# A change to a kernel

A Trainium2 kernel in raw Bass. Each change is traced through the code before it is run; then its result is given, and at the end why.

## The inputs

From the reference program:

~~~python
kernel_name = 'mk_conv_seq_d1_conv_nchw256_6c61c6'
~~~

The reference program's inputs, by name, type and shape:

~~~text
x: float32 [8, 256, 96, 96]
L0_conv_qkv_w: float32 [768, 256]
L0_conv_qkv_b: float32 [768]
L0_conv_proj_w: float32 [256, 256]
L0_conv_proj_b: float32 [256]
L0_conv_lpe_w: float32 [256, 1, 3, 3]
L0_conv_lpe_b: float32 [256]
L0_conv_lpe_scale: float32 [1]
L0_conv_rpb_table: float32 [529, 8]
L0_conv_ec_w: float32 [1, 1, 3, 3]
L0_conv_bn1_g: float32 [1]
L0_conv_bn1_b: float32 [1]
L0_conv_nl_w: float32 [1, 1]
L0_conv_nl_b: float32 [1]
L0_conv_fr_w: float32 [256, 256, 1, 1]
L0_conv_bn2_g: float32 [256]
L0_conv_bn2_b: float32 [256]
~~~

## The kernel

This version passes the check below. Parts that the changes do not touch are left out, as marked.

~~~python
import math
from contextlib import ExitStack
import numpy as np
import concourse.bass as bass
from concourse import mybir
from concourse.alu_op_type import AluOpType as ALU
ACT = mybir.ActivationFunctionType
AX = mybir.AxisListType
F32 = mybir.dt.float32
U32 = mybir.dt.uint32
C, H, W = 256, 96, 96
HEADS, WS, HD = 8, 12, 32
L = WS * WS
HL = L // 2
CT = C // 128
HG = 4
LC = 5
QN = 2 * L + 16
NS = H // WS
NP = W // (2 * WS)
NT = NP * 4
SW = WS * W
SCALE = HD ** -0.5
# ... lines 24 to 27 left out
def shape_constants():
# ... lines 29 to 33 left out
    rowsum = dct.sum(1)
    shifts = np.zeros((96, 3, 96))
    for d in range(3):
# ... lines 37 to 52 stand in the diff
def build(nc, a, out, B):
    NSTRIP = B * NS
    yscr = nc.dram_tensor("y_scratch", [B, C, HW], F32, kind="Internal").ap()
    bscr = nc.dram_tensor("bias_scratch", [L, HEADS, L], F32, kind="Internal").ap()
    x = a["x"]
    with ExitStack() as ctx:
        def sb(name, shape):
            return ctx.enter_context(nc.sbuf_tensor(name, shape, F32))
        def sem(name):
            return ctx.enter_context(nc.semaphore(name))
        wqkv = sb("wqkv", [128, CT, 3 * C])
        wproj = sb("wproj", [128, CT, C])
        negbias = sb("negbias", [128, CT, LC, L])
# ... lines 66 to 72 stand in the diff
        pb = sb("pb", [96, C])
        lw = sb("lw", [128, CT, 9])
        lb = sb("lb", [128, CT])
        mask = sb("mask", [96, B, 96])
# ... lines 77 to 79 left out
        tick = sb("tick", [128, 4])
        AH = sb("AH", [128, C * 96])
        xs = [sb(f"xs{i}", [128, CT, WS + 2, W]) for i in range(2)]
        WORKN = 18056
        work = sb("work", [128, WORKN])
        used = {}
        def carve(phase, *shape):
            n = int(np.prod(shape))
            at = used.get(phase, 0)
            used[phase] = at + n
            assert at + n <= WORKN, (phase, at + n)
            v = work[:, at:at + n]
            names = "abcd"[:len(shape)]
# ... lines 93 to 108 stand in the diff
        mrow = carve("a", WS)
        rowt = [carve("a", C) for _ in range(2)]
        wfr = carve("f", CT, C)
# ... lines 112 to 118 left out
        def upper(i):
            at = 128 * 96 + i * CT * 384
# ... lines 121 to 144 left out
        ones96 = carve("n", 96)
        NB1 = AH[0:96, 0:128 * 96].rearrange("p (k c) -> p k c", c=128)
        NF = AH[:, 128 * 96:128 * 96 + 96 * 96].rearrange("p (k l) -> p k l", l=96)
# ... lines 148 to 164 stand in the diff
        n_x = [sem(f"n_x{i}") for i in range(8)]
        f_in = [sem(f"f_in{i}") for i in range(8)]
# ... lines 167 to 173 stand in the diff
            values = [v if isinstance(v, int) else eng.snap(v) for _, v in waits]
            for value in values:
                eng.compute_val(value)
            eng.wait_ge(S["consts_in"], 16 * NCONST)
            for (which, _), value in zip(waits, values):
                eng.wait_ge(which, value)
# ... lines 180 to 196 stand in the diff
            for dst, src in (
# ... lines 198 to 204 stand in the diff
                (lb[:], a["lpe_b"]),
                (bn2[:, 0, :], a["bn2_g"]),
                (bn2[:, 1, :], a["bn2_b"]),
                (shift[0:96], a["c_shift"].rearrange("p (a b) -> p a b", a=3)),
            ):
                sy.dma_start(dst, src).then_inc(S["consts_in"], 16)
# ... lines 211 to 226 left out
            def load_strip(b, s, par, where):
                xi = x[bass.ds(b, 1)].rearrange("b (t p) h w -> p (b t) h w", p=128)
                rows = [(0, s * WS - 1, 1), (1, s * WS, WS), (WS + 1, s * WS + WS, 1)]
                for at, r0, n in rows:
                    if (where == "top" and at == 0) or (where == "bottom" and at == WS + 1):
                        src = a["c_zero"].rearrange("p (t h w) -> p t h w", t=CT, h=1)
                        n = 1
                    else:
                        src = xi[:, :, bass.ds(r0, n), :]
# ... lines 236 to 242 stand in the diff
            def image(b, last):
                with sy.Fori(1, NS // 2 - 1) as i:
# ... lines 245 to 289 left out
        def _(g):
            g.memset(negbias[:], 0.0).then_inc(S["setup_pool"], 1)
            g.memset(emap, 0.0).then_inc(S["setup_pool"], 1)
# ... lines 293 to 299 stand in the diff
                wait_apart(g, (S["n_erow"], u + 1))
                for j in range(4):
                    g.dma_start(emt[24 * j:24 * j + 24, :], erows[32 * j:32 * j + 1, :]
                                .rearrange("p (k l) -> p k l", l=96)).then_inc(S["n_emt"], 16)
# ... lines 304 to 315 left out
            g.wait_ge(S["bias_rows"], 16 * L)
            for j in range(HG):
                g.dma_start(negbias[:, :, j, :], bscr[0:128, j:j + HG + 1:HG, :]).then_inc(S["bias_in"], 16)
                g.dma_start(negbias[32 * j:32 * j + L - 128, :, HG, :],
                            bscr[128:L, j:j + HG + 1:HG, :]).then_inc(S["bias_in"], 16)
            if both < B * CT:
                with g.Fori(both, B * CT) as u:
# ... lines 323 to 329 stand in the diff
                        if p == NP:
                            wait_apart(g, (S[f"xs_in{1 - par}"], (n + par) * 24 + 48))
                        if p >= 2:
                            wait_apart(g, (S["piece"], (n * NP + p - 2) * NPC + 6))
                        for ct in range(CT):
                            last = g.tensor_copy(
                                xw[p % 2][:, ct, 0:2 * L].rearrange("p (v h w) -> p v h w", v=2, w=WS),
# ... lines 337 to 350 stand in the diff
                                        rden[t % 4].unsqueeze(2).broadcast_to([128, LC, L - 128]),
                                        ALU.mult).then_inc(S["norm_done"], 1)
                        g.tensor_tensor(sp[t % 4][:, :, L - 128:L], sp[t % 4][:, :, L - 128:L],
                                        rden[t % 4].unsqueeze(2).broadcast_to([128, LC, 128]),
                                        ALU.mult).then_inc(S["norm_done"], 1)
                    if first:
                        wait_apart(g, (S["xs_in0"], n * 24 + 48))
                        windows(0)
                        windows(1)
                        for i in range(2):
                            g.memset(q_sb[i][:, :, 2 * L:QN], 0.0).then_inc(S["q_pad"], 1)
# ... lines 362 to 380 stand in the diff
                with g.Fori(0, NCH // 2) as i:
                    for par in range(2):
# ... lines 383 to 394 left out
            for k in range(8):
                g.wait_ge(f_out[k], 16 * B)
# ... lines 397 to 413 stand in the diff
                               ACT.Copy).then_inc(S["m_cmap"], 1)
            act.wait_ge(S["m_sqrt_in"], 1)
            act.activation(sc[0:96, 12:13], sc[0:96, 11:12], ACT.Sqrt).then_inc(S["m_sqrt"], 1)
            act.wait_ge(S["m_ab"], 1)
            for b in range(B):
                act.activation(le[0:96, b, :], cmap[0:96, b, :], ACT.Relu, bias=sc[0:96, 14:15],
                               scale=sc[0:96, 13:14], accum_out=accb[0:96, b:b + 1]).then_inc(S["m_le"], 1)
            act.wait_ge(S["m_pool"], 1)
            act.activation(ngb[0:96], ps[0:96, 4, 0:B], ACT.Sigmoid, bias=sc[0:96, 3:4],
                           scale=sc[0:96, 16:17]).then_inc(S["m_ng"], 1)
            act.wait_ge(S["m_le"], B)
# ... lines 425 to 445 stand in the diff
                            o = act.activation(v_sb[p % 2][:, k - 4], ps[:, psM, 0:C + CT * HD], ACT.Copy)
                        o.then_inc(S["piece_out"], 1)
                    def exps(t):
                        for c in range(LC):
                            act.wait_ge(S["sb_ready"], n * 80 + LC * t + c + 1)
                            o = act.activation(sp[t % 4][:, c, :], sp[t % 4][:, c, :], ACT.Exp, scale=-1.0,
# ... lines 452 to 466 stand in the diff
                        for i in range(4):
                            piece_out(i)
                        exps(0)
# ... lines 470 to 492 stand in the diff
                act.wait_ge(S["image_done"], b * 4 + 4)
                def b1_out(q, par):
# ... lines 495 to 532 left out
            with act.Fori(0, B) as b:
                for k in range(8):
                    act.wait_ge(f_in[k], b * 16 + 16)
                    act.activation(fb[k], fb[k], ACT.Gelu, scale=bn2s[:, 4, k // 4:k // 4 + 1],
                                   bias=bn2s[:, 5, k // 4:k // 4 + 1]).then_inc(f_gelu[k], 1)
        @block.vector
        def _(v):
# ... lines 540 to 545 stand in the diff
                    base = u * 8
                    for kk in range(24):
                        v.wait_ge(S["n_f"], u * 24 + kk + 1)
                        v.tensor_reduce(mm[:, 0, kk:kk + 1], NF[:, 4 * kk:4 * kk + 4, :], AX.XY, ALU.max)
                        last = v.tensor_reduce(mm[:, 1, kk:kk + 1], NF[:, 4 * kk:4 * kk + 4, :], AX.XY, ALU.min)
                    last.then_inc(S["n_chain"], 1)
                    v.wait_ge(S["n_chain"], base + 1)
                    v.tensor_reduce(mx[:, 0:1], mm[:, 0, :], AX.X, ALU.max).then_inc(S["n_chain"], 1)
                    v.tensor_reduce(mx[:, 1:2], mm[:, 1, :], AX.X, ALU.min).then_inc(S["n_chain"], 1)
                    v.wait_ge(S["n_chain"], base + 2)
                    v.tensor_scalar(mx[:, 2:3], mx[:, 0:1], 1e-6, None, ALU.add).then_inc(S["n_chain"], 1)
                    v.wait_ge(S["n_chain"], base + 4)
                    v.reciprocal(mx[:, 2:3], mx[:, 2:3]).then_inc(S["n_chain"], 1)
                    v.wait_ge(S["n_chain"], base + 5)
                    v.tensor_copy(rrep, mx[:, 2:3].broadcast_to([128, 32])).then_inc(S["n_r"], 1)
                    v.wait_ge(S["n_e"], u + 1)
                    v.tensor_copy(mx[:, 3:4], ps[:, 7, 511:512]).then_inc(S["n_chain"], 1)
                    v.wait_ge(S["n_chain"], base + 6)
                    v.tensor_scalar(erows[:], ps[:, 3:8, :].rearrange("p n k -> p (n k)")[:, 0:2304], mx[:, 3:4], None,
# ... lines 565 to 571 stand in the diff
                    else:
                        v.wait_ge(S["n_chain"], base - 1)
                        v.tensor_tensor(eb, eb, emt, ALU.add).then_inc(S["n_chain"], 1)
                    v.wait_ge(S["n_chain"], base + 7)
                    v.tensor_copy(mx[:, 0:1], mx[:, 2:3]).then_inc(S["n_chain"], 1)
                    v.wait_ge(S["n_chain"], base + 8)
# ... lines 578 to 583 left out
            v.tensor_scalar(esum[:], esum[:], 1.0 / C, None, ALU.mult).then_inc(S["n_ec"], 1)
# ... lines 585 to 615 left out
            v.tensor_tensor(mask[:], le[0:96], ngb[0:96].unsqueeze(2).broadcast_to([96, B, 96]),
                            ALU.mult).then_inc(S["m_done"], 1)
            v.wait_ge(S["bias_in"], 16 * NBIAS)
            v.tensor_scalar(negbias[:], negbias[:], -1.0, None, ALU.mult).then_inc(S["setup_vec"], 1)
# ... lines 620 to 631 stand in the diff
                                out=sp[t % 4][:, c, :], in0=psS[c],
                                in1=negbias[:, t % 2, c, :], scale=1.0, scalar=BIG, op0=ALU.add, op1=ALU.min,
                                accum_out=mn[t % 4][:, c:c + 1]).then_inc(S["sb_ready"], 1)
                    def recip(t):
# ... lines 636 to 691 stand in the diff
                    v.wait_ge(S["f2"], b * NCH + q + 1)
                    v.tensor_copy(msb[par][0:96], ps[0:96, 2 + par, 384:388])
# ... lines 694 to 731 left out
                for ct in range(CT):
                    dst = agg[:, ct, bass.ds(b, 1), :].rearrange("p b s -> p (b s)")
# ... lines 734 to 755 left out
        def _(pe):
            def mmul(o, l, r, start=True, stop=True):
# ... lines 758 to 765 stand in the diff
                    if q >= 3:
                        pe.wait_ge(S["n_b1"], u * 32 + q - 2)
                    for i in range(4):
# ... lines 769 to 785 stand in the diff
                        mmul(ps[32 * j:32 * j + 32, 3 + n, 0:w], rrep, flat[:, 2304 * j + 512 * n:2304 * j + 512 * n + w])
# ... lines 787 to 792 stand in the diff
                                           eye[0:96, 0:96])
            last.then_inc(S["n_et"], 1)
# ... lines 795 to 802 left out
            mmul(ps[0:96, 2, 0:1], ones96[0:96], sc[0:96, 7:8]).then_inc(S["m_mean"], 1)
            pe.wait_ge(S["m_var_in"], 1)
            mmul(ps[0:96, 3, 0:1], ones96[0:96], sc[0:96, 10:11]).then_inc(S["m_var"], 1)
            pe.wait_ge(S["m_le"], B)
            mmul(ps[0:96, 4, 0:B], ones96[0:96], accb[0:96]).then_inc(S["m_pool"], 1)
# ... lines 808 to 814 stand in the diff
                        if k == 0:
                            pe.wait_ge(S["xw_ready"], n * NP + p + 1)
                        if i:
# ... lines 818 to 825 stand in the diff
                            for kt in range(CT):
                                mmul(ps[:, psM, 0:C], xp[:, kt, t0 + L - 128:t0 + L], wqkv[:, kt, 2 * C:3 * C],
                                     start=kt == 0, stop=kt == CT - 1)
                            for kt in range(CT):
                                wv = wqkv[:, kt, 2 * C:3 * C].rearrange("p (g j d) -> p g j d", g=CT, j=HG)
                                for j in range(HG):
# ... lines 832 to 914 stand in the diff
                def f1(q):
                    if q >= 2:
# ... lines 917 to 986 left out
def kernel(**inputs):
# ... lines 988 to 990 left out
    B = arrays["x"].shape[0]
# ... lines 992 to 998 left out
~~~

## The check

Each version is built for the chip and then run in the instruction-level simulator with its race detector on. The run must end, and the outputs must be finite and agree with the reference within bounds. A version can fail by a data race, a semaphore race, a deadlock, NaN or inf, wrong values, a read of memory that it has not written, or a refusal by the build. The simulator fills memory that was never written with NaN and refuses most reads of bytes that still belong to an earlier tile.

## Change 1, to the kernel above

~~~diff
--- before.py
+++ after.py
@@ -37,16 +37,12 @@
         for y in range(96):
             if 0 <= y + d - 1 < 96:
                 shifts[y + d - 1, d, y] = 1
-    blocks = np.zeros((128, HG, 32))
-    for j in range(HG):
-        blocks[32 * j:32 * j + 32, j] = 1
     f = lambda a: np.ascontiguousarray(a, np.float32)
     return {
         "c_dct": f(np.concatenate([dct, rowsum[:, None]], 1)),
         "c_mean": f(np.repeat(rowsum[:, None] / (96 * 96), 96, 1)),
         "c_inv": f(inv),
         "c_shift": f(shifts.reshape(96, 288)),
-        "c_block": f(blocks.reshape(128, 128)),
         "c_eye": f(np.eye(128)),
         "c_zero": f(np.zeros((128, CT * W))),
     }
@@ -66,7 +62,6 @@
         dct = sb("dct", [96, 97])
         meanm = sb("meanm", [96, 96])
         inv = sb("inv", [96, 96])
-        block1 = sb("block1", [128, HG, 32])
         eye = sb("eye", [128, 128])
         qb = sb("qb", [128, 6])
         nqb = sb("nqb", [128, CT])
@@ -93,16 +88,18 @@
             return v if len(shape) == 1 else v.rearrange(
                 f"p ({' '.join(names)}) -> p {' '.join(names)}", **dict(zip(names[1:], shape[1:])))
         A = AH[0:96, :].rearrange("p (c h) -> p c h", h=96)
-        xw = [carve("a", CT, 2 * L) for _ in range(2)]
+        xwin = carve("a", 2, CT, 2 * L)
+        xw = [xwin[:, i] for i in range(2)]
         q_sb = [carve("a", CT, QN) for _ in range(2)]
         k_sb = [carve("a", CT, 2 * L) for _ in range(2)]
         v_sb = [carve("a", 2, C + CT * HD) for _ in range(2)]
-        qbd = [carve("a", HG, 32) for _ in range(2)]
         sp = [carve("a", LC, L) for _ in range(4)]
         pt = [carve("a", HG + 1, L) for _ in range(2)]
         rest = [carve("a", LC, 32) for _ in range(4)]
-        ostrip = carve("a", CT, WS, W)
-        lpe = carve("a", CT, WS, W)
+        ostrip = [carve("a", CT, WS, W) for _ in range(2)]
+        HS = WS // 2
+        lpe = [carve("a", CT, HS, W) for _ in range(2)]
+        lpe_end = xwin.rearrange("p i t n -> p (i t n)").rearrange("p (t h w) -> p t h w", t=CT, h=HS)
         mn = [carve("a", LC) for _ in range(4)]
         den = [carve("a", LC) for _ in range(4)]
         rden = [carve("a", LC) for _ in range(4)]
@@ -148,17 +145,18 @@
         ps = ctx.enter_context(nc.psum_tensor("ps", [128, 8, 512], F32))
         psS = [ps[:, c % HG, L * (c // HG):L * (c // HG) + L] for c in range(LC)]
         psT = ps[:, 4, :].rearrange("p (h q) -> p h q", h=HG)
+        psRow = 3
         psTL = ps[:, 5, 0:128]
         psTR = ps[:, 5, 128:128 + L]
         psO = ps[:, 6, 0:L]
         psM = 7
         S = {n: sem(n) for n in (
             "consts_in taps_in setup_vec setup_pool bias_rows bias_in "
-            "n_st1 n_b1 n_st2 n_f n_chain n_r n_e n_free n_erow n_emt n_et n_ec "
+            "n_st1 n_b1 n_st2 n_f n_chain n_r n_e n_erow n_emt n_et n_ec "
             "m_band m_conv m_cmap m_chain m_mean_in m_mean m_var_in m_var m_sqrt_in m_sqrt m_ab m_le m_pool "
             "m_ng m_sig m_done "
-            "wfr_in q_pad xs_in0 xs_in1 xw_ready piece piece_out qbd_ready scores sb_ready exp_done rden_ready norm_done "
-            "ptrans pt_a pt_d av o_out lpe_step row_ps row_mask a_row mrow_ready image_done "
+            "wfr_in q_pad xs_in0 xs_in1 xw_ready piece piece_out scores sb_ready exp_done rden_ready norm_done "
+            "ptrans prest pt_a pt_d av o_out lpe_step row_ps row_mask a_row mrow_ready image_done "
             "f1 b1_ready f2 abs_ready tg_ready gate_ready g_ready i1 h_ready xc_in0 xc_in1 zps z_ready yps y_ready "
             "stat y_out0 y_out1 agg_step "
             "bnf_step bnf_sqrt_in bnf_sqrt bnf_ready").split()}
@@ -167,7 +165,7 @@
         f_gelu = [sem(f"f_gelu{i}") for i in range(8)]
         f_out = [sem(f"f_out{i}") for i in range(8)]
         fb = [AH[:, 2304 * i:2304 * (i + 1)] for i in range(8)]
-        NCONST, NTAPS, NBIAS = 14, 6, 2 * HG
+        NCONST, NTAPS, NBIAS = 13, 6, 2 * HG
         def bc(v, n):
             return v.rearrange("(a n) -> a n", a=1).broadcast_to([n, v.shape[0]])
         def wait_apart(eng, *waits):
@@ -180,17 +178,24 @@
         NPC = 6
         def pieces_at(t, last):
             p, k = (t + 1) // 4 + 1, (t + 1) % 4
-            return [] if last and p >= NP else [NPC * p + i for i in ((0, 1), (2, 3), (4,), (5,))[k]]
+            return [] if last and p >= NP else [NPC * p + i for i in ((0,), (1, 2), (3,), (4, 5))[k]]
+        def row_at(t):
+            return t - 2 if 2 <= t < 8 else t - 4 if t >= 10 else None
+        def rows_before(t):
+            return sum(row_at(i) is not None for i in range(t))
+        def taps_at(t, head, last):
+            share = lambda i, n: list(range(18 * i // n, 18 * (i + 1) // n))
+            if t < 8:
+                return [] if head else [(1, k) for k in share(t, 8)]
+            if not last:
+                return [(0, k) for k in share(t - 8, 8)]
+            return [(0, k) for k in share(t - 8, 5)] if t < 13 else [(1, k) for k in share(t - 13, 3)]
         def each_strip(eng, strip):
-            with eng.Fori(0, NS - 1) as s:
-                strip(s, False)
-            strip(NS - 1, True)
-        def each_strip_by_parity(eng, strip):
+            strip(0, 0, head=True)
             with eng.Fori(0, NS // 2 - 1) as i:
-                strip(i * 2, 0, False)
-                strip(i * 2 + 1, 1, False)
-            strip(NS - 2, 0, False)
-            strip(NS - 1, 1, True)
+                strip(i * 2 + 1, 1)
+                strip(i * 2 + 2, 0)
+            strip(NS - 1, 1, last=True)
         block = ctx.enter_context(nc.Block())
         @block.sync
         def _(sy):
@@ -198,7 +203,7 @@
                 (wqkv[:], a["wqkvT"].rearrange("(t p) n -> p t n", p=128)),
                 (wproj[:], a["wprojT"].rearrange("(t p) n -> p t n", p=128)),
                 (dct[:], a["c_dct"]), (meanm[:], a["c_mean"]), (inv[:], a["c_inv"]),
-                (block1[:].rearrange("p a b -> p (a b)"), a["c_block"]), (eye[:], a["c_eye"]),
+                (eye[:], a["c_eye"]),
                 (qb[:], a["qkv_b"]),
                 (pb[:], bc(a["proj_b"], 96)),
                 (lw[:], a["lpe_w"].rearrange("(t p) n -> p t n", p=128)),
@@ -236,7 +241,7 @@
                     sy.dma_start(xs[par][:, :, at:at + n, :], src).then_inc(S[f"xs_in{par}"], 16)
             def after_strip(b, s):
                 n = b * NS + s
-                wait_apart(sy, (S["xw_ready"], n * NP - NP), (S["lpe_step"], n * 18 - 18))
+                wait_apart(sy, (S["xw_ready"], n * NP - NP), (S["lpe_step"], n * 36 - 36))
             load_strip(0, 0, 0, "top")
             load_strip(0, 1, 1, "inner")
             sy.wait_ge(S["m_done"], 1)
@@ -293,7 +298,6 @@
             g.memset(ones, 1.0).then_inc(S["setup_pool"], 1)
             g.memset(ones96[0:96], 1.0 / 96).then_inc(S["setup_pool"], 1)
             g.memset(tick[:, 3:4], 0.0).then_inc(S["setup_pool"], 1)
-            g.memset(tick[:, 0:1], 0.0).then_inc(S["n_free"], 1)
             g.wait_ge(S["setup_pool"], 5)
             tab = a["rpb_rev"]
             def sum_rows(u):
@@ -323,7 +327,7 @@
                     sum_rows(u)
             g.wait_ge(S["m_done"], 1)
             with g.Fori(0, B) as b:
-                def strip(s, par, last, first=False):
+                def strip(s, par, head=False, last=False, first=False):
                     n = b * NS + s
                     def windows(p):
                         src = xs[par if p < NP else 1 - par]
@@ -337,14 +341,6 @@
                                 src[:, ct, 1:WS + 1, 2 * WS * (p % NP):2 * WS * (p % NP + 1)]
                                 .rearrange("p h (v w) -> p v h w", v=2))
                         last.then_inc(S["xw_ready"], 1)
-                    def block_diagonal(t):
-                        p, v, hg = t // 4, t // 2 % 2, t % 2
-                        g.wait_ge(S["piece_out"], (n * NP + p) * NPC + hg + 1)
-                        if t >= 2:
-                            g.wait_ge(S["scores"], n * NT + t - 1)
-                        q = q_sb[p % 2][:, hg, L * v + 128:L * v + 160]
-                        g.tensor_tensor(qbd[t % 2], q.unsqueeze(1).broadcast_to([128, HG, 32]), block1[:],
-                                        ALU.mult).then_inc(S["qbd_ready"], 1)
                     def normalise(t):
                         g.wait_ge(S["rden_ready"], n * NT + t + 1)
                         g.tensor_tensor(rest[t % 4][:, :, 0:L - 128], sp[t % 4][:, :, 0:L - 128],
@@ -362,19 +358,15 @@
                         for i in range(4):
                             g.memset(rest[i], 0.0).then_inc(S["q_pad"], 1)
                         wait_apart(g, (S["q_pad"], b * 6 + 6))
-                        for t in range(4):
-                            block_diagonal(t)
                         normalise(0)
                         return
                     for t in range(NT):
-                        if t % 4 == 1 and not (last and t // 4 + 2 >= NP):
-                            windows(t // 4 + 2)
-                        if not (last and t + 4 >= NT):
-                            block_diagonal(t + 4)
                         if not (last and t + 1 >= NT):
                             normalise(t + 1)
-                strip(0, 0, False, first=True)
-                each_strip_by_parity(g, strip)
+                        if t % 4 == 2 and not (last and t // 4 + 2 >= NP):
+                            windows(t // 4 + 2)
+                strip(0, 0, first=True)
+                each_strip(g, strip)
                 g.wait_ge(S["norm_done"], (b * (NS * NT) + NS * NT) * 2)
                 g.tensor_tensor(tick[:, 0:1], tick[:, 3:4], tick[:, 3:4], ALU.add).then_inc(S["image_done"], 1)
                 wait_apart(g, (S["image_done"], b * 4 + 4))
@@ -397,17 +389,25 @@
         @block.scalar
         def _(act):
             act.wait_ge(S["consts_in"], 16 * NCONST)
-            with act.Fori(0, B * CT) as u:
+            def b1_half(u):
                 for q in range(32):
                     act.wait_ge(S["n_st1"], u * 32 + q + 1)
                     act.activation(NB1[:, :, 4 * q:4 * q + 4],
                                    ps[0:96, q % 3, 0:384].rearrange("p (c k) -> p k c", k=96),
                                    ACT.Copy).then_inc(S["n_b1"], 1)
+            def freq_half(u, first=False):
                 for kk in range(24):
                     act.wait_ge(S["n_st2"], u * 24 + kk + 1)
+                    if kk == 0 and not first:
+                        act.wait_ge(S["n_e"], u)
                     act.activation(NF[:, 4 * kk:4 * kk + 4, :],
                                    ps[:, 3 + kk % 4, 0:384].rearrange("p (c k) -> p c k", k=96),
                                    ACT.Abs).then_inc(S["n_f"], 1)
+            b1_half(0)
+            freq_half(0, first=True)
+            with act.Fori(1, B * CT) as u:
+                b1_half(u)
+                freq_half(u)
             act.wait_ge(S["m_conv"], 1)
             for b in range(B):
                 act.activation(cmap[0:96, b, :], ps[0:96, b // 4, 96 * (b % 4):96 * (b % 4) + 96],
@@ -425,21 +425,21 @@
             act.activation(le[0:96], le[0:96], ACT.Sigmoid, scale=-1.0, bias=1.0).then_inc(S["m_sig"], 1)
             act.wait_ge(S["m_done"], 1)
             with act.Fori(0, B) as b:
-                def strip(s, last, first=False):
+                def strip(s, par, head=False, last=False, first=False):
                     n = b * NS + s
                     def piece_out(i):
                         p, k = i // NPC, i % NPC
                         act.wait_ge(S["piece"], n * (NP * NPC) + i + 1)
-                        if k < 2:
+                        hg = k // 2
+                        if k < 4:
                             if p >= 2:
                                 act.wait_ge(S["scores"], n * NT + 4 * (p - 1))
-                            o = act.activation(q_sb[p % 2][:, k, 0:2 * L], ps[:, psM, 0:2 * L], ACT.Identity,
-                                               bias=nqb[:, k:k + 1], scale=-SCALE)
-                        elif k < 4:
-                            if p >= 2:
-                                act.wait_ge(S["scores"], n * NT + 4 * (p - 1))
-                            o = act.activation(k_sb[p % 2][:, k - 2, :], ps[:, psM, 0:2 * L], ACT.Identity,
-                                               bias=qb[:, k:k + 1])
+                        if k in (0, 2):
+                            o = act.activation(q_sb[p % 2][:, hg, 0:2 * L], ps[:, psM, 0:2 * L], ACT.Identity,
+                                               bias=nqb[:, hg:hg + 1], scale=-SCALE)
+                        elif k in (1, 3):
+                            o = act.activation(k_sb[p % 2][:, hg, :], ps[:, psM, 0:2 * L], ACT.Identity,
+                                               bias=qb[:, 2 + hg:3 + hg])
                         else:
                             if p >= 2:
                                 act.wait_ge(S["av"], n * NT + 4 * (p - 1))
@@ -452,15 +452,16 @@
                                                bias=mn[t % 4][:, c:c + 1], accum_out=den[t % 4][:, c:c + 1])
                         o.then_inc(S["exp_done"], 1)
                     def pt_out(t):
-                        act.wait_ge(S["ptrans"], n * 2 * NT + 2 * t + 2)
+                        act.wait_ge(S["ptrans"], n * NT + t + 1)
                         if t >= 2:
                             act.wait_ge(S["av"], n * NT + t - 1)
                         act.activation(pt[t % 2][:, 0:HG, 0:128], psT, ACT.Copy).then_inc(S["pt_a"], 1)
                     def o_out(t):
-                        p, v, hg = t // 4, t // 2 % 2, t % 2
+                        at, side = (t, par) if t >= 0 else (t + NT, 1 - par)
+                        p, v, hg = at // 4, at // 2 % 2, at % 2
                         w0 = 2 * WS * p + WS * v
                         act.wait_ge(S["av"], n * NT + t + 1)
-                        act.activation(ostrip[:, hg, :, w0:w0 + WS],
+                        act.activation(ostrip[side][:, hg, :, w0:w0 + WS],
                                        psO.rearrange("p (h w) -> p h w", w=WS), ACT.Identity,
                                        bias=qb[:, 4 + hg:5 + hg]).then_inc(S["o_out"], 1)
                     if first:
@@ -470,23 +471,23 @@
                         for i in range(4, 6):
                             piece_out(i)
                         exps(1)
-                        for i in range(6, 8):
-                            piece_out(i)
+                        piece_out(6)
                         return
                     for t in range(NT):
-                        if t >= 2:
+                        if not (head and t < 2):
                             o_out(t - 2)
                         if not (last and t + 2 >= NT):
                             exps(t + 2)
                         made = pieces_at(t, last)
-                        for i in made[:-1]:
+                        for i in made[:1]:
                             piece_out(i)
                         pt_out(t)
-                        for i in made[-1:]:
+                        for i in made[1:]:
                             piece_out(i)
-                    o_out(NT - 2)
-                    o_out(NT - 1)
-                strip(0, False, first=True)
+                    if last:
+                        o_out(NT - 2)
+                        o_out(NT - 1)
+                strip(0, 0, first=True)
                 each_strip(act, strip)
                 act.wait_ge(S["o_out"], b * (NS * NT) + NS * NT)
                 act.activation(tick[:, 1:2], tick[:, 3:4], ACT.Copy).then_inc(S["image_done"], 1)
@@ -540,6 +541,7 @@
             v.wait_ge(S["consts_in"], 16 * NCONST)
             v.tensor_scalar(nqb[:], qb[:, 0:CT], -SCALE, None, ALU.mult).then_inc(S["setup_vec"], 1)
             v.wait_ge(S["setup_pool"], 5)
+            v.tensor_copy(tick[:, 2:3], tick[:, 3:4]).then_inc(S["a_row"], 1)
             with v.Fori(0, B) as b:
                 for ct in range(CT):
                     u = b * CT + ct
@@ -565,7 +567,6 @@
                                     ALU.subtract).then_inc(S["n_erow"], 1)
                     v.wait_ge(S["n_emt"], u * 64 + 64)
                     v.wait_ge(S["n_erow"], u + 1)
-                    v.tensor_copy(tick[:, 2:3], tick[:, 3:4]).then_inc(S["n_free"], 1)
                     eb = esum[:, bass.ds(b, 1), :].rearrange("p b l -> p (b l)")
                     if ct == 0:
                         v.tensor_copy(eb, emt).then_inc(S["n_chain"], 1)
@@ -620,12 +621,12 @@
             v.wait_ge(S["setup_vec"], 2)
             v.wait_ge(S["m_done"], 1)
             with v.Fori(0, B) as b:
-                def strip(s, par, last, first=False):
+                def strip(s, par, head=False, last=False, first=False):
                     n = b * NS + s
                     def scores_out(t):
                         waits = [(S["scores"], n * NT + t + 1)]
                         if t >= 4:
-                            waits.append((S["ptrans"], n * (2 * NT) + 2 * (t - 3)))
+                            waits.append((S["ptrans"], n * NT + t - 3))
                         wait_apart(v, *waits)
                         for c in range(LC):
                             v.tensor_tensor_reduce(
@@ -636,56 +637,85 @@
                         v.wait_ge(S["exp_done"], n * NT + t + 1)
                         v.reciprocal(rden[t % 4], den[t % 4]).then_inc(S["rden_ready"], 1)
                     def pt_out(t):
-                        v.wait_ge(S["ptrans"], n * 2 * NT + 2 * t + 1)
-                        if t >= 2:
+                        v.wait_ge(S["prest"], n * NT + t + 1)
+                        if not head or t >= 2:
                             v.wait_ge(S["av"], n * NT + t - 1)
                         v.tensor_copy(pt[t % 2][:, 0:HG, 128:L], psTL.rearrange("p (h q) -> p h q", h=HG)
                                       [:, :, 0:L - 128]).then_inc(S["pt_d"], 1)
                         v.tensor_copy(pt[t % 2][:, HG, :], psTR).then_inc(S["pt_d"], 1)
                     taps_order = [4, 0, 1, 2, 3, 5, 6, 7, 8]
-                    def lpe_step(k):
+                    def lpe_step(half, k):
+                        m, side = (n, par) if half == 0 or last_half else (n - 1, 1 - par)
+                        dst = lpe_end if last_half else lpe[half]
                         ct, tap = k % 2, taps_order[k // 2]
                         dy, dx = tap // 3, tap % 3
-                        if k == 0:
+                        y0 = HS * half
+                        if k == 0 and half == 0:
                             v.wait_ge(S[f"xs_in{par}"], (n - par) * 24 + 48)
+                        if k == 0 and last_half:
+                            v.wait_ge(S["piece"], (n * NP + NP) * NPC)
                         if tap == 4:
-                            v.tensor_scalar(lpe[:, ct], xs[par][:, ct, 1:WS + 1, :], lw[:, ct, 4:5], lb[:, ct:ct + 1],
-                                            ALU.mult, ALU.add).then_inc(S["lpe_step"], 1)
+                            v.tensor_scalar(dst[:, ct], xs[side][:, ct, y0 + 1:y0 + 1 + HS, :], lw[:, ct, 4:5],
+                                            lb[:, ct:ct + 1], ALU.mult, ALU.add).then_inc(S["lpe_step"], 1)
                             return
-                        v.wait_ge(S["lpe_step"], n * 18 + k - 1)
+                        v.wait_ge(S["lpe_step"], m * 36 + (18 * half + k - 1))
                         w0, w1 = max(0, 1 - dx), min(W, W + 1 - dx)
-                        v.scalar_tensor_tensor(lpe[:, ct, :, w0:w1], xs[par][:, ct, dy:dy + WS, w0 + dx - 1:w1 + dx - 1],
-                                               lw[:, ct, tap:tap + 1], lpe[:, ct, :, w0:w1],
+                        v.scalar_tensor_tensor(dst[:, ct, :, w0:w1],
+                                               xs[side][:, ct, y0 + dy:y0 + dy + HS, w0 + dx - 1:w1 + dx - 1],
+                                               lw[:, ct, tap:tap + 1], dst[:, ct, :, w0:w1],
                                                ALU.mult, ALU.add).then_inc(S["lpe_step"], 1)
+                    def row_masked(m, r, bank):
+                        v.wait_ge(S["row_ps"], m * WS + r + 1)
+                        if r == 0:
+                            v.wait_ge(S["mrow_ready"], m + 1)
+                        v.scalar_tensor_tensor(rowt[r % 2][0:96], ps[0:96, bank, C:2 * C], mrow[0:96, r:r + 1], pb[:],
+                                               ALU.mult, ALU.add).then_inc(S["row_mask"], 1)
+                    def row_added(m, r, bank, y):
+                        v.wait_ge(S["row_mask"], m * WS + r + 1)
+                        v.tensor_tensor(A[:, :, bass.ds(y, 1)].rearrange("p c h -> p (c h)"), ps[0:96, bank, 0:C],
+                                        rowt[r % 2][0:96], ALU.add).then_inc(S["a_row"], 1)
+                    def mask_rows(y):
+                        v.tensor_copy(mrow[0:96], mask[:, bass.ds(b, 1), bass.ds(y, WS)]
+                                      .rearrange("p b h -> p (b h)")).then_inc(S["mrow_ready"], 1)
+                    last_half = False
                     if first:
                         for t in range(3):
                             scores_out(t)
                         recip(0)
                         recip(1)
                         return
-                    v.tensor_copy(mrow[0:96], mask[:, bass.ds(b, 1), bass.ds(s * WS, WS)]
-                                  .rearrange("p b h -> p (b h)")).then_inc(S["mrow_ready"], 1)
                     for t in range(NT):
+                        if t == 0 and not head:
+                            mask_rows(s * WS - WS)
+                        if not (head and t == 0):
+                            pt_out(t - 1)
                         if not (last and t + 3 >= NT):
                             scores_out(t + 3)
+                        steps = taps_at(t, head, last)
+                        last_half = last and t >= 13
+                        r = None if head else row_at(t)
+                        for half, k in steps[:1]:
+                            lpe_step(half, k)
+                        if r is not None:
+                            row_masked(n - 1, r, psRow)
+                        for half, k in steps[1:2]:
+                            lpe_step(half, k)
+                        if r is not None:
+                            row_added(n - 1, r, psRow, s * WS - WS + r)
                         if not (last and t + 2 >= NT):
                             recip(t + 2)
-                        pt_out(t)
-                        for k in range(18 * t // (NT - 1), 18 * (t + 1) // (NT - 1)):
-                            if k < 18:
-                                lpe_step(k)
-                    v.wait_ge(S["mrow_ready"], n + 1)
-                    for r in range(WS):
-                        v.wait_ge(S["row_ps"], n * WS + r + 1)
-                        rp = ps[0:96, r % 4, :]
-                        v.scalar_tensor_tensor(rowt[r % 2][0:96], rp[:, C:2 * C], mrow[0:96, r:r + 1], pb[:],
-                                               ALU.mult, ALU.add).then_inc(S["row_mask"], 1)
-                        v.wait_ge(S["row_mask"], n * WS + r + 1)
-                        v.tensor_tensor(A[:, :, bass.ds(s * WS + r, 1)].rearrange("p c h -> p (c h)"), rp[:, 0:C],
-                                        rowt[r % 2][0:96], ALU.add).then_inc(S["a_row"], 1)
-                    v.wait_ge(S["a_row"], n * WS + WS)
-                strip(0, 0, False, first=True)
-                each_strip_by_parity(v, strip)
+                        for half, k in steps[2:]:
+                            lpe_step(half, k)
+                    if last:
+                        pt_out(NT - 1)
+                        v.wait_ge(S["a_row"], n * WS + 1)
+                        mask_rows(s * WS)
+                        for r in range(WS):
+                            row_masked(n, r, r % 4)
+                            row_added(n, r, r % 4, s * WS + r)
+                        v.wait_ge(S["a_row"], n * WS + WS + 1)
+                strip(0, 0, first=True)
+                each_strip(v, strip)
                 v.tensor_copy(tick[:, 2:3], tick[:, 3:4]).then_inc(S["image_done"], 1)
                 v.wait_ge(S["image_done"], b * 4 + 4)
                 def centre(q, par):
@@ -758,8 +788,11 @@
                 return nc.tensor.matmul(o, l, r, start=start, stop=stop)
             pe.wait_ge(S["consts_in"], 16 * NCONST)
             pe.wait_ge(S["setup_pool"], 5)
-            with pe.Fori(0, B * CT) as u:
+            flat = NF.rearrange("p k l -> p (k l)")
+            def first_step(u, before=None):
                 for q in range(32):
+                    if q == 24 and before is not None:
+                        energy(before)
                     g = q // 4
                     if q % 4 == 0:
                         pe.wait_ge(n_x[g], u * 16 + 16)
@@ -769,17 +802,19 @@
                         last = mmul(ps[0:96, q % 3, 96 * i:96 * i + 96], xg[g][0:96, 4 * (q % 4) + i, :],
                                     dct[:, 0:96])
                     last.then_inc(S["n_st1"], 1)
+            def second_step(u, first=False):
                 pe.wait_ge(S["n_b1"], u * 32 + 32)
-                pe.wait_ge(S["n_free"], u + 1)
+                if not first:
+                    pe.wait_ge(S["n_erow"], u)
                 for kk in range(24):
                     if kk >= 4:
                         pe.wait_ge(S["n_f"], u * 24 + kk - 3)
                     for i in range(4):
                         last = mmul(ps[:, 3 + kk % 4, 96 * i:96 * i + 96], NB1[:, 4 * kk + i, :], dct[:, 0:96])
                     last.then_inc(S["n_st2"], 1)
+            def energy(u):
                 pe.wait_ge(S["n_f"], u * 24 + 24)
                 pe.wait_ge(S["n_r"], u + 1)
-                flat = NF.rearrange("p k l -> p (k l)")
                 for n in range(5):
                     w = min(512, 2304 - 512 * n)
                     for j in range(4):
@@ -787,6 +822,13 @@
                 for j in range(4):
                     last = mmul(ps[32 * j:32 * j + 32, 7, 511:512], rrep, mx[:, 1:2])
                 last.then_inc(S["n_e"], 1)
+            first_step(0)
+            second_step(0, first=True)
+            with pe.Fori(1, B * CT) as u:
+                pe.wait_ge(S["n_b1"], u * 32)
+                first_step(u, u - 1)
+                second_step(u)
+            energy(B * CT - 1)
             pe.wait_ge(S["n_ec"], 1)
             for b in range(B):
                 last = nc.tensor.transpose(ps[0:96, 4 + b // 4, 96 * (b % 4):96 * (b % 4) + 96], esum[:, b, :],
@@ -808,7 +850,7 @@
             pe.wait_ge(S["m_done"], 1)
             pe.wait_ge(S["setup_vec"], 2)
             with pe.Fori(0, B) as b:
-                def strip(s, last, first=False):
+                def strip(s, par, head=False, last=False, first=False):
                     n = b * NS + s
                     def piece(i):
                         p, k = i // NPC, i % NPC
@@ -818,8 +860,9 @@
                             pe.wait_ge(S["piece_out"], n * (NP * NPC) + i)
                         xp = xw[p % 2]
                         if k < 4:
+                            at = 128 * (2 * (k % 2) + k // 2)
                             for kt in range(CT):
-                                last = mmul(ps[:, psM, 0:2 * L], wqkv[:, kt, 128 * k:128 * k + 128], xp[:, kt, :],
+                                last = mmul(ps[:, psM, 0:2 * L], wqkv[:, kt, at:at + 128], xp[:, kt, :],
                                             start=kt == 0, stop=kt == CT - 1)
                         else:
                             t0 = L * (k - 4)
@@ -832,83 +875,114 @@
                                     last = mmul(ps[32 * j:32 * j + 32, psM, C:C + CT * HD], xp[:, kt, t0:t0 + 32],
                                                 wv[:, :, j, :], start=kt == 0, stop=kt == CT - 1)
                         last.then_inc(S["piece"], 1)
-                    def score(t):
+                    def few_scores(t):
                         p, v, hg = t // 4, t // 2 % 2, t % 2
-                        pe.wait_ge(S["qbd_ready"], n * NT + t + 1)
-                        pe.wait_ge(S["piece_out"], (n * NP + p) * NPC + 3 + hg)
+                        pe.wait_ge(S["piece_out"], (n * NP + p) * NPC + 2 * hg + 2)
                         if t >= 1:
                             pe.wait_ge(S["sb_ready"], n * 80 + LC * t)
                         for j in range(HG):
-                            mmul(psS[j], q_sb[p % 2][32 * j:32 * j + 32, hg, L * v:L * v + 128],
+                            mmul(psS[HG][32 * j:32 * j + 32],
+                                 q_sb[p % 2][32 * j:32 * j + 32, hg, L * v + 128:L * v + 160],
                                  k_sb[p % 2][32 * j:32 * j + 32, hg, L * v:L * v + L])
-                        mmul(psS[HG], qbd[t % 2].rearrange("p j i -> p (j i)"),
-                             k_sb[p % 2][:, hg, L * v:L * v + L]).then_inc(S["scores"], 1)
+                    def score(t, rows=None):
+                        p, v, hg = t // 4, t // 2 % 2, t % 2
+                        for j in range(HG):
+                            if j == psRow and rows is not None:
+                                pe.wait_ge(S["a_row"], rows)
+                            last = mmul(psS[j], q_sb[p % 2][32 * j:32 * j + 32, hg, L * v:L * v + 128],
+                                        k_sb[p % 2][32 * j:32 * j + 32, hg, L * v:L * v + L])
+                        last.then_inc(S["scores"], 1)
                     def transposes(t):
                         pe.wait_ge(S["norm_done"], n * 2 * NT + 2 * t + 2)
-                        if t >= 1:
+                        if not head or t >= 1:
+                            pe.wait_ge(S["pt_a"], n * NT + t)
                             pe.wait_ge(S["pt_d"], n * 2 * NT + 2 * t)
                         nc.tensor.transpose(psTL, sp[t % 4][:, HG, L - 128:L], eye[:])
                         nc.tensor.transpose(psTR[:, 0:128], rest[t % 4][:, 0:HG].rearrange("p h k -> p (h k)"), eye[:])
                         for j in range(HG):
+                            last = nc.tensor.transpose(psT[:, j, :], sp[t % 4][:, j, L - 128:L], eye[:])
+                        last.then_inc(S["ptrans"], 1)
+                    def few_transposes(t):
+                        for j in range(HG):
                             last = mmul(psTR[32 * j:32 * j + 32, 128:L], rest[t % 4][32 * j:32 * j + 32, HG],
                                         eye[32 * j:32 * j + 32, 32 * j:32 * j + L - 128])
-                        last.then_inc(S["ptrans"], 1)
-                        if t >= 1:
-                            pe.wait_ge(S["pt_a"], n * NT + t)
-                        for j in range(HG):
-                            last = nc.tensor.transpose(psT[:, j, :], sp[t % 4][:, j, L - 128:L], eye[:])
-                        last.then_inc(S["ptrans"], 1)
-                    def attend(t):
-                        p, v, hg = t // 4, t // 2 % 2, t % 2
+                        last.then_inc(S["prest"], 1)
+                    def attend_few(t):
+                        at = t % NT
+                        p, v, hg = at // 4, at // 2 % 2, at % 2
                         pe.wait_ge(S["pt_a"], n * NT + t + 1)
                         pe.wait_ge(S["pt_d"], n * 2 * NT + 2 * t + 2)
-                        pe.wait_ge(S["piece_out"], (n * NP + p) * NPC + 5 + v)
-                        if t >= 1:
+                        pe.wait_ge(S["piece_out"], (n * NP + t // 4) * NPC + 5 + v)
+                        if not head or t >= 1:
                             pe.wait_ge(S["o_out"], n * NT + t)
                         for j in range(HG):
+                            few = slice(32 * j, 32 * j + L - 128)
+                            mmul(psO[32 * j:32 * j + 32], v_sb[p % 2][few, v, C + HD * hg:C + HD * hg + HD],
+                                 pt[t % 2][few, HG, :], start=True, stop=False)
+                    def attend(t):
+                        at = t % NT
+                        p, v, hg = at // 4, at // 2 % 2, at % 2
+                        for j in range(HG):
                             ch = 128 * hg + 32 * j
-                            mmul(psO[32 * j:32 * j + 32], v_sb[p % 2][:, v, ch:ch + 32], pt[t % 2][:, j, :],
-                                 start=True, stop=False)
-                        for j in range(HG):
-                            few = slice(32 * j, 32 * j + L - 128)
-                            last = mmul(psO[32 * j:32 * j + 32], v_sb[p % 2][few, v, C + HD * hg:C + HD * hg + HD],
-                                        pt[t % 2][few, HG, :], start=False, stop=True)
+                            last = mmul(psO[32 * j:32 * j + 32], v_sb[p % 2][:, v, ch:ch + 32], pt[t % 2][:, j, :],
+                                        start=False, stop=True)
                         last.then_inc(S["av"], 1)
+                    def row(m, r, bank, side, ends=False):
+                        if r == 0:
+                            pe.wait_ge(S["o_out"], m * NT + NT)
+                        if r % HS == 0:
+                            pe.wait_ge(S["lpe_step"], m * 36 + 18 * (r // HS) + 18)
+                        src = lpe[r // HS] if r < HS or not ends else lpe_end
+                        for ct in range(CT):
+                            nc.tensor.transpose(ps[0:96, bank, C + 128 * ct:C + 128 * ct + 128], src[:, ct, r % HS, :],
+                                                eye[:])
+                        for ct in range(CT):
+                            last = mmul(ps[0:96, bank, 0:C], ostrip[side][:, ct, r, :], wproj[:, ct, :],
+                                        start=ct == 0, stop=ct == CT - 1)
+                        last.then_inc(S["row_ps"], 1)
                     if first:
                         for i in range(4):
                             piece(i)
                         for t in range(3):
+                            few_scores(t)
                             score(t)
-                        for i in range(4, 8):
+                        for i in range(4, 7):
                             piece(i)
+                        few_scores(3)
                         return
                     for t in range(NT):
                         if not (last and t + 3 >= NT):
-                            score(t + 3)
+                            score(t + 3, None if head else (n - 1) * WS + rows_before(t) + 1)
                         made = pieces_at(t, last)
-                        for i in made[:-1]:
+                        for i in made[:1]:
                             piece(i)
                         transposes(t)
-                        for i in made[-1:]:
+                        r = None if head else row_at(t)
+                        if r is not None:
+                            if not (last and t + 3 >= NT):
+                                pe.wait_ge(S["sb_ready"], n * 80 + LC * (t + 3) + psRow + 1)
+                            pe.wait_ge(S["a_row"], (n - 1) * WS + r + 1)
+                            row(n - 1, r, psRow, 1 - par)
+                        for i in made[1:]:
                             piece(i)
-                        if t >= 1:
+                        few_transposes(t)
+                        if not (head and t == 0):
+                            attend_few(t - 1)
+                        if not (last and t + 4 >= NT):
+                            few_scores(t + 4)
+                        if not (head and t == 0):
                             attend(t - 1)
-                    attend(NT - 1)
-                    if not last:
-                        pe.wait_ge(S["sb_ready"], n * 80 + LC * (NT + 3))
-                    pe.wait_ge(S["o_out"], n * NT + NT)
-                    pe.wait_ge(S["lpe_step"], n * 18 + 18)
-                    for r in range(WS):
-                        if r >= 4:
-                            pe.wait_ge(S["a_row"], n * WS + r - 3)
-                        for ct in range(CT):
-                            nc.tensor.transpose(ps[0:96, r % 4, C + 128 * ct:C + 128 * ct + 128], lpe[:, ct, r, :], eye[:])
-                        for ct in range(CT):
-                            last = mmul(ps[0:96, r % 4, 0:C], ostrip[:, ct, r, :], wproj[:, ct, :],
-                                        start=ct == 0, stop=ct == CT - 1)
-                        last.then_inc(S["row_ps"], 1)
-                    pe.wait_ge(S["a_row"], n * WS + WS)
-                strip(0, False, first=True)
+                    if last:
+                        attend_few(NT - 1)
+                        attend(NT - 1)
+                        for r in range(WS):
+                            if r < 4:
+                                pe.wait_ge(S["a_row"], n * WS + 1)
+                            else:
+                                pe.wait_ge(S["a_row"], n * WS + r - 2)
+                            row(n, r, r % 4, par, ends=True)
+                        pe.wait_ge(S["a_row"], n * WS + WS + 1)
+                strip(0, 0, first=True)
                 each_strip(pe, strip)
                 mmul(ps[0:96, psM, 0:1], eye[:, 0:96], eye[:, 0:1]).then_inc(S["image_done"], 1)
                 pe.wait_ge(S["image_done"], b * 4 + 4)
~~~

### Trace

1. Diff inventory, in order.
- `c_block`/`block1` are removed and `NCONST` goes 14→13.
- `xw` becomes views of `xwin`; `qbd` is dropped; `ostrip` is doubled; `lpe` becomes two half-strips, with `lpe_end` over `xwin`.
- `psRow = 3`; `n_free` and `qbd_ready` are removed and `prest` is added.
- `pieces_at`, `row_at`, `taps_at` and `each_strip` are new.
- Sync: the `lpe_step` threshold is rescaled to 36.
- Pool: `block_diagonal` is removed and `windows` moves.
- Scalar: setup is split, pieces are reordered, `o_out` lags across strips.
- Vector: an initial `a_row` tick; half-strip taps; rows inside the strip; `pt_out(t-1)`.
- PE: `energy(u-1)` inside `first_step(u)`; `few_scores`, `few_transposes`, `attend_few`; delayed rows.

2. Space. The named phase "a" carves are xwin 1152, q 1216, k 1152, v 1280, sp 2880, pt 1440, rest 640, ostrip 4608, lpe 2304, mn/den/rden 60, mrow 12 and rowt 512. They sum to 17256 of 18056 elements, a margin of 3200 bytes. Any carve in unseen lines cannot be added. `lpe_end` needs 2·6·96 = 1152, exactly the size of `xwin`.

3. Constants. The list loses one DMA, so 13 increments of 16 match `16 * NCONST`. `setup_pool` still counts to 5. The deleted tick memset incremented only `n_free`, whose waits are gone too.

4. Setup overlap. Does `energy(u-1)` read NF while it is rewritten? `freq_half(u)` waits `n_e >= u`, which `energy(u-1)` supplies. Does `second_step(u)` overwrite banks 3..6 before the vector subtracts? It waits `n_erow >= u`. NB1 is rewritten only after Scalar passed the last `n_st2` of u-1. These close. Where the staging tiles lie is in unseen lines.

5. Piece order. For k = 0..3, `at` is 0, 256, 128, 384: q0, k0, q1, k1. Scalar stores q for 0 and 2, k for 1 and 3. The first strip call makes 0..6; t=0 makes 7,8; t=1 makes 9; t=2 makes 10,11; t=3 makes 12; t=15 makes 30, which is piece 6 of the next strip. In the last strip t=10 ends with 22,23. `few_scores(4)` at t=0 wants piece_out 8, and pieces 6 and 7 precede it. `few_scores(5)` at t=1 wants 10, and piece 9 was made. No cycle here.

6. Bank 0. Can `few_scores(t+4)` write columns 144:288 while Vector reads tile t+3? It waits `sb_ready >= n*80 + 5*(t+4)`, all five reads of tile t+3. `score(t+4)` follows it on PE and inherits the wait. Closed.

7. Bank 3. `row` writes all 512 columns. It waits `sb_ready` at 5(t+3)+4, past the read of psS[3], and `a_row` at (n-1)·12+r+1, where the extra 1 is Vector's first tick. At t=2, r=0 that is (n-1)·12+1, already met. `score(t+3)` waits `rows_before(t)+1` before j=3. At t=8 that is 6+1, the sixth row's add. In the tail, r=4 waits n·12+2, row 0 added. Closed.

8. Taps and rows. Row 0 at t=2 wants lpe_step m·36+18, done in the previous strip at t 8..15. Row 6 at t=10 wants m·36+36, done at t<8 of this strip. `lpe[0]` is rewritten from t=8, after Vector passed `row_ps` for row 5 at t=7. `lpe_end` waits `piece` (n·NP+NP)·6, so the last reader of xw is finished. Sync waits n·36-36, the same strip as before.

9. Attention. `attend_few` opens each quadrant with start=True and `attend` continues with start=False in the same quadrant. The Trainium skill's PSUM page states that clearing is per bank and quadrant, so four interleaved quadrants do not clear each other. `rest[t%4]` reuse: Vector passes `prest` in `pt_out(t-1)` before `scores_out(t+3)`, hence before the matching normalise. `o_out` at t=0 uses `at=14` and side `1-par`. All consistent.

10. Removed block `block_diagonal`: which waits went with it? It read `q_sb[p % 2][:, hg, L*v+128:L*v+160]` on Pool, after `wait_apart(g, (S["q_pad"], b * 6 + 6))`. PE then waited `qbd_ready`. Now PE reads that slice itself. For t=2: p=0, v=1, hg=0, columns 272:304. Columns 288:304 are the pad, written only by `g.memset(q_sb[i][:, :, 2 * L:QN], 0.0)`.

11. Is that memset ordered before `few_scores(2)`? Pool order for an image is `windows(0)`, `windows(1)`, then the memsets, then the q_pad wait, then `normalise(0)`. PE in the first call runs pieces 0..3, whose only Pool wait is `xw_ready >= n*NP + 1`, supplied by `windows(0)`, before the memsets. `few_scores(2)` waits `piece_out` 2 and `sb_ready` 10. `piece_out` comes from Scalar, which waits `piece` and prints no q_pad wait. `sb_ready` 10 comes from Vector after `scores` 1 and 2, and those come from PE. None of these chains passes through a Pool event later than `windows(0)`.

12. Could another edge supply it? `norm_done` first reaches PE in `transposes(0)`, after the first call. `xw_ready` +2 is waited by piece 6, also after `few_scores(2)`. Neither would help anyway: `windows(1)` precedes the memset. `m_done` is before the image loop. The previous image's q_pad values do not cover this image's memset. So the pad write on Pool and the matmul read on PE are unordered. In time the memset probably lands first, since `few_scores(2)` follows ten Vector reductions; so stale or NaN bytes are less likely than a report of missing order.

13. Weighing. Bank, row, tap and piece counts all close. The remaining fault is the dropped q_pad ordering, present on every schedule as a missing edge and met in the first strip of image 0. `few_scores(2)` reading `q_sb[0]` columns 288:304 against Pool's memset is forecast to be reported as a data race.

Verdict before the run: it fails with a data race (chance of passing: 12 in 100).

### Result

The version failed with a data race.

~~~text
RaceCondition: Single-core race (core 0)
READ(work) without proper synchronization with prior op WRITE(work) which is Pool instruction #230, but this READ is only synchronized with Pool instructions through #227.
Prior Instruction I-870 :  PL Memset out=[dt.float32@work_set+1440:[[18056, 128], [304, 2], [1, 16]]] mode=Const constant=0  update:S[q_pad]++1
Current Instruction I-8333 :  PE Matmult wait:S[sb_ready]>=R[PE_tmp_8330] out=[dt.float32@ps_set+144:[[4096, 32], [1, 144]]] in=[dt.float32@work_set+2512:[[18056, 32], [1, 144]], dt.float32@work_set+1424:[[18056, 32], [1, 32]]] start_tensor_calc=True stop_tensor_calc=True tile_size=(32, 32) tile_position=(0, 0) 
~~~

## Trying a fix

Steps 10 to 12 found this fault: Pool #230 is the memset at 1440 = 1152 + 288, and the PE read of 32 columns from 1424 is `few_scores(2)`, ordered only through #227. PE needs the image's full `q_pad` count, six increments, before these reads.

~~~diff
--- before.py
+++ after.py
@@ -944,4 +944,5 @@
                         for i in range(4):
                             piece(i)
+                        pe.wait_ge(S["q_pad"], b * 6 + 6)
                         for t in range(3):
                             few_scores(t)
~~~

The wait orders both query pads before every later read by PE, so `few_scores(3)` and the tiles of `q_sb[1]` are covered too. Pool reaches the memsets without needing a score, so no cycle arises. Pool itself waits for the same six before the next image's increments, so the count is safe. The remaining risk is a second race in the reordered strips or setup that the first one hid. Chance of passing: 76 in 100.

The patched version passed the check.

The run confirms that the added `q_pad` wait closes the reported race and that the check finds no second fault behind it; nothing ran on a chip. The patch cures the fault. It gives up the overlap of the first two tiles' scores with the memsets; the wait could stand before `few_scores(2)`. "PE needs the image's full `q_pad` count, six increments" overstates it: `few_scores(2)` and `few_scores(3)` read only `q_sb[0]`, which one memset pads.

## Why change 1 failed

The rule, from the message: a read must be synchronized with the prior write. Before the change `block_diagonal` read the pad on Pool after `wait_apart(g, (S["q_pad"], b * 6 + 6))`, and PE waited `qbd_ready`. Harm on a chip is unclear: finite stale rows meet zeros of `eye` in `few_transposes`, while NaN or inf could spread. The Trainium skill's architecture page says engines synchronize only through semaphores.

The trace in hindsight. The forecast was right, by the right cause. Steps 10 and 11 decided it, and the message confirms both. Two remarks are false. Step 1 calls `pieces_at` and `each_strip` new, but both stand in the earlier version and are rewritten; only `row_at` and `taps_at` of its four names are new. Step 12 says of `norm_done` and `xw_ready` that "Neither would help anyway". That holds for `xw_ready`, but `norm_done` is incremented by `normalise(0)`, after the memsets and the `q_pad` wait, so it would order the read; it fails to only because PE first waits for it in `transposes(0)`, after `few_scores(2)`. The forecast depends on neither remark. Step 2 left unseen carves open; the patched version, with the same carves, settles that they fit. The remark in step 12 that "In time the memset probably lands first" is a timing guess that no run on a chip tests; in the simulator the message names the memset as the prior instruction. The trace named no second fault, and the patched version supports its closings for banks, rows, taps and pieces.

To carry over. When a helper step on one engine is removed and its consumer reads the source directly, list every writer of the slice actually read, padding included, and check that the new reader is ordered after each of those writes, by a wait of its own or through a chain of waits. A wait that only protected the helper's own output may go with the helper.
